# A change to a kernel

A Trainium2 kernel in Tile. Each change is traced through the code before it is run; then its result is given, and at the end why.

## The reference

~~~python
import numpy as np
import jax
import jax.numpy as jnp
def _softmax(x, axis=-1):
    return jax.nn.softmax(x, axis=axis)
def _gelu(x):
    return jax.nn.gelu(x, approximate=True)
def _silu(x):
    return jax.nn.silu(x)
def _sigmoid(x):
    return jax.nn.sigmoid(x)
def _layernorm(x, axis=-1, eps=1e-05):
    m = jnp.mean(x, axis=axis, keepdims=True)
    v = jnp.var(x, axis=axis, keepdims=True)
    return (x - m) / jnp.sqrt(v + eps)
def _scatter_add(tgt, idx, src, axis=0):
    return tgt.at[idx].add(src)
def _segment_sum(src, seg, n):
    return jax.ops.segment_sum(src, seg, n)
kernel_name = 'mk_cond_resid_d1_seqx_r4_8c6c49'
def setup_inputs(seed: int=0):
    np.random.seed(seed)
    _w = jnp.asarray
    def _rec_inputs():
        import jax
        import jax.numpy as jnp
        _rk = jax.random.key(seed)
        x = -0.0002928 + 1 * jax.random.normal(jax.random.fold_in(_rk, 1), (64, 64, 256), jnp.float32)
        _lenS = 64 - jax.random.randint(jax.random.fold_in(_rk, 7), (64,), 0, max(1, 64 // 4) + 1, jnp.int32)
        _lenS2 = 64 - jax.random.randint(jax.random.fold_in(_rk, 8), (64,), 0, max(1, 64 // 4) + 1, jnp.int32)
        cond_256 = -0.106481 + 1.03144 * jax.random.normal(jax.random.fold_in(_rk, 11), (64, 64), jnp.float32)
        return (x, cond_256)
    x, cond_256 = _rec_inputs()
    def _L0_cond_setup():
        import jax, jax.numpy as jnp
        import numpy as np
        TOP_K = 2
        EPS = 1e-06
        B, S, H, G, E, M = (2, 512, 256, 64, 8, 512)
        key = jax.random.key(seed)
        ks = jax.random.split(key, 16)
        s_h = 1.0 / np.sqrt(H)
        s_g = 1.0 / np.sqrt(G)
        s_m = 1.0 / np.sqrt(M)
        return {'x': jax.random.normal(ks[0], (B, S, H), jnp.float32), 'genre_embed': jax.random.normal(ks[1], (B, 1, G), jnp.float32), 'rms_w': jnp.ones((H,), jnp.float32), 'wg_W': jax.random.normal(ks[2], (H, E), jnp.float32) * s_h, 'wg_b': jnp.zeros((E,), jnp.float32), 'gg_W': jax.random.normal(ks[3], (G, E), jnp.float32) * s_g, 'gg_b': jnp.zeros((E,), jnp.float32), 'W1': jax.random.normal(ks[4], (E, H, M), jnp.float32) * s_h, 'b1': jnp.zeros((E, M), jnp.float32), 'W2': jax.random.normal(ks[5], (E, M, M), jnp.float32) * s_m, 'b2': jnp.zeros((E, M), jnp.float32), 'W3': jax.random.normal(ks[6], (E, M, H), jnp.float32) * s_m, 'b3': jnp.zeros((E, H), jnp.float32)}
    _L0_cond_all = _L0_cond_setup()
    _L0_cond_in = {k: v for k, v in _L0_cond_all.items() if k in ('rms_w', 'wg_W', 'wg_b', 'gg_W', 'gg_b', 'W1', 'b1', 'W2', 'b2', 'W3', 'b3')}
    del _L0_cond_all
    return {'x': x, 'cond_256': cond_256, 'L0_cond_rms_w': _L0_cond_in['rms_w'], 'L0_cond_wg_W': _L0_cond_in['wg_W'], 'L0_cond_wg_b': _L0_cond_in['wg_b'], 'L0_cond_gg_W': _L0_cond_in['gg_W'], 'L0_cond_gg_b': _L0_cond_in['gg_b'], 'L0_cond_W1': _L0_cond_in['W1'], 'L0_cond_b1': _L0_cond_in['b1'], 'L0_cond_W2': _L0_cond_in['W2'], 'L0_cond_b2': _L0_cond_in['b2'], 'L0_cond_W3': _L0_cond_in['W3'], 'L0_cond_b3': _L0_cond_in['b3']}
def reference(x, cond_256, L0_cond_rms_w, L0_cond_wg_W, L0_cond_wg_b, L0_cond_gg_W, L0_cond_gg_b, L0_cond_W1, L0_cond_b1, L0_cond_W2, L0_cond_b2, L0_cond_W3, L0_cond_b3):
    import jax
    import jax.numpy as jnp
    def _L0_cond_ref(x, genre_embed, rms_w, wg_W, wg_b, gg_W, gg_b, W1, b1, W2, b2, W3, b3):
        import jax, jax.numpy as jnp
        import numpy as np
        TOP_K = 2
        EPS = 1e-06
        E = W1.shape[0]
        var = jnp.mean(x * x, axis=-1, keepdims=True)
        xn = rms_w * (x * jax.lax.rsqrt(var + EPS))
        gate = xn @ wg_W + wg_b + (genre_embed @ gg_W + gg_b)
        gate_w = jax.nn.softmax(gate, axis=-1)
        topk_w, topk_i = jax.lax.top_k(gate_w, TOP_K)
        cw = jnp.sum(jax.nn.one_hot(topk_i, E, dtype=x.dtype) * topk_w[..., None], axis=-2)
        h1 = jax.nn.relu(jnp.einsum('bsh,ehm->bsem', x, W1) + b1)
        h2 = jax.nn.relu(jnp.einsum('bsem,emn->bsen', h1, W2) + b2)
        out_e = jnp.einsum('bsen,enh->bseh', h2, W3) + b3
        return jnp.einsum('bseh,bse->bsh', out_e, cw)
    x = x + _L0_cond_ref(x, cond_256[:, None, :], L0_cond_rms_w, L0_cond_wg_W, L0_cond_wg_b, L0_cond_gg_W, L0_cond_gg_b, L0_cond_W1, L0_cond_b1, L0_cond_W2, L0_cond_b2, L0_cond_W3, L0_cond_b3)
    return x
_drawn_inputs = setup_inputs
def setup_inputs(seed=0):
    import zlib
    import numpy as np
    out = dict(_drawn_inputs(seed))
    spreads = {'L0_cond_rms_w': (1.0, 0.2),
     'L0_cond_wg_b': (0.0, 0.1),
     'L0_cond_gg_b': (0.0, 0.1),
     'L0_cond_b1': (0.0, 0.32),
     'L0_cond_b2': (0.0, 0.1),
     'L0_cond_b3': (0.0, 0.1)}
    factors = {}
    for name, (base, spread) in spreads.items():
        noise = np.random.default_rng([zlib.crc32(name.encode()), seed]).standard_normal(out[name].shape)
        drawn = base * np.exp(spread * noise) if base else spread * noise
        out[name] = jnp.asarray(drawn.astype(out[name].dtype))
    for name, factor in factors.items():
        out[name] = (out[name] * factor).astype(out[name].dtype)
    return out
~~~

## The kernel

This version passes the check below. Parts that the changes do not touch are left out, as marked.

~~~python
from contextlib import ExitStack
import concourse.bass as bass
import concourse.tile as tile
from concourse import mybir
from concourse.bass import ts
from concourse.masks import make_identity
from concourse._compat import with_exitstack
F32 = mybir.dt.float32
F16 = mybir.dt.float16
I32 = mybir.dt.int32
AF = mybir.ActivationFunctionType
ALU = mybir.AluOpType
AX = mybir.AxisListType
# ... lines 14 to 16 left out
def kernel_body(
    ctx: ExitStack,
    tc: tile.TileContext,
    x: bass.AP,
    cond: bass.AP,
    rms_w: bass.AP,
    wg_W: bass.AP,
    wg_b: bass.AP,
    gg_W: bass.AP,
    gg_b: bass.AP,
    W1: bass.AP,
    b1: bass.AP,
    W2: bass.AP,
    b2: bass.AP,
    W3: bass.AP,
    b3: bass.AP,
    out: bass.AP,
):
    nc = tc.nc
    V = nc.vector
    P = 128
    B, S, H = x.shape
    G = cond.shape[1]
    E, _, M = W1.shape
    NT = B * S
    NI = NT // P
    TPB = 4
    NG = NI // TPB
    HC = H // P
    MC = M // P
    REP = P // B
    TOPK = 2
    NA = 8
# ... lines 50 to 58 stand in the diff
    orows = out.rearrange("b s h -> (b s) h")
    xr = xrows.rearrange("(p i) h -> p i h", p=P)
    our = orows.rearrange("(p i) h -> p i h", p=P)
    cwdA = tc.dram_tile([NT, E], F32, name="cwdA")
    cwdR = tc.dram_tile([NT, E], F32, name="cwdR")
    const = ctx.enter_context(tc.tile_pool(name="const", bufs=1))
    wall = ctx.enter_context(tc.tile_pool(name="wall", bufs=1))
    psum = ctx.enter_context(tc.tile_pool(name="psum", bufs=1, space=bass.MemoryType.PSUM))
    PB = [psum.tile([P, 512], F32, tag=f"pb{k}", name=f"pb{k}") for k in range(8)]
    def buf(pool, shape, name, dt=F32):
        return pool.tile(shape, dt, tag=name, name=name)
    rings = {}
    def ring(pool, shape, tag, bufs, b, dt=F32):
        if tag not in rings:
            rings[tag] = [buf(pool, shape, f"{tag}_{k}", dt) for k in range(bufs)]
        return rings[tag][b % bufs]
    rwT = const.tile([P, HC], F32, name="rwT")
    nc.scalar.dma_start(rwT, rms_w.rearrange("(c p) -> p c", p=P))
    wg_in = const.tile([P, HC, E], F32, name="wg_in")
# ... lines 78 to 82 left out
    nc.scalar.dma_start(gg_sb[G : G + 1, :], gg_b.unsqueeze(0))
    nc.scalar.dma_start(gg_sb[G + 1 : G + 2, :], wg_b.unsqueeze(0))
    vecs = const.tile([2 * E * MC, P], F32, name="vecs")
    b3_sb = const.tile([P, E, H], F32, name="b3_sb")
    w1a = wall.tile([P, E, HC, M], F32, name="w1a")
    w2a = wall.tile([P, E, MC, M], F32, name="w2a")
    w3a = wall.tile([P, E, MC, H], F32, name="w3a")
    big = wall.tile([P, NG - GA, TPB, H], F32, name="big")
    bigf = big.rearrange("p j k h -> p (j k h)")
    hid = wall.tile([P, 4, MC, BT], F32, name="hid")
    ident = const.tile([P, P], F32, name="ident")
    make_identity(nc, ident)
    ones = const.tile([P, P], F32, name="ones")
    nc.gpsimd.memset(ones, 1.0)
    tri = const.tile([P, P], F32, name="tri")
    nc.gpsimd.affine_select(
        out=tri, in_=ones, pattern=[[1, P]], compare_op=ALU.is_gt, fill=0.0, base=0, channel_multiplier=-1
    )
    seg = const.tile([P, E, NB], F32, name="seg")
    nc.gpsimd.memset(seg, 1.0)
    nc.gpsimd.memset(seg[:, :, 0:1], 0.0)
    segA = const.tile([P, E, NA], F32, name="segA")
    nc.gpsimd.memset(segA, 1.0)
    nc.gpsimd.memset(segA[:, :, 0:1], 0.0)
    segT = const.tile([P, NB, E], F32, name="segT")
    nc.gpsimd.memset(segT, 1.0)
    nc.gpsimd.memset(segT[:, :, 0:1], 0.0)
# ... lines 110 to 116 stand in the diff
    nc.gpsimd.iota(toka, [[1, NA]], base=-OFFA, channel_multiplier=NI, allow_small_or_imprecise_dtypes=True)
    tokc = const.tile([P, NI], F32, name="tokc")
    nc.gpsimd.iota(tokc, [[1, NI]], base=-NT // 2, channel_multiplier=NI, allow_small_or_imprecise_dtypes=True)
    tokv = const.tile([P, NI], F32, name="tokv")
    tok16 = const.tile([P, NI], F16, name="tok16")
    idxA = const.tile([P, E], I32, name="idxA")
    idxR = const.tile([P, NREST], I32, name="idxR")
    ebt = const.tile([P, NREST], I32, name="ebt")
    nex = const.tile([P, 1], I32, name="nex")
    vT = const.tile([P, 2, E, MC], F32, name="vT")
    xin = [big[:, j % (NG - GA)] for j in range(NG)]
    def load_x(j):
        nc.sync.dma_start(xin[j], xr[:, ts(j, TPB), :])
    gx = ctx.enter_context(tc.tile_pool(name="gx", bufs=1))
    def t2(name, n, dt=F32):
        return buf(gx, [P, n], name, dt)
    def t3(name, n):
        return buf(gx, [P, n, E], name)
    def te(name, dt=F32):
        return buf(gx, [P, E], name, dt)
    cw8B = t3("cw8B", NI)
    warm, ggate = te("warm"), te("ggate")
    wg_sb = buf(gx, [P, HC, 32], "wg_sb")
    condT = buf(gx, [G + 2, B, REP], "condT")
    ss = t2("ss", NI)
    graw = t3("graw", NI)
    gTs = buf(gx, [P, TPB * P], "gTs")
    ohA = buf(gx, [P, P, GC], "hotA", F16)
    sqs = {"A": buf(gx, [P, H], "sqA", F16), "V": buf(gx, [P, H], "sqV", F16)}
    TB = [PB[k] for k in (0, 1, 2, 5)]
    def squares(i, eng):
        xi = xin[i // TPB][:, i % TPB, :]
        if eng == "A":
            nc.scalar.activation(sqs[eng], xi, AF.Square, accum_out=ss[:, i : i + 1])
        else:
            V.tensor_tensor_reduce(sqs[eng], xi, xi, 1.0, 0.0, ALU.mult, ALU.add, ss[:, i : i + 1])
    def turn(j, c, n, eng):
        turn_pe(j, c, n)
        turn_copy(n, eng)
    def turn_pe(j, c, n):
        for k in range(TPB):
            nc.tensor.transpose(TB[n][:, ts(k, P)], xin[j][:, k, ts(c, P)], ident)
    def turn_copy(n, eng):
        tp, xTc = TB[n], hid[:, n].rearrange("p c t -> p (c t)")
        if eng == "V":
            V.tensor_copy(xTc, tp)
        else:
            nc.scalar.copy(xTc, tp)
    def gates(c, bufs, bank=PB[3], q0=0):
        for q, n in enumerate(bufs, q0):
            nc.tensor.matmul(
                bank[32 * q : 32 * q + 32, :],
                lhsT=wg_sb[:, c, :],
                rhs=hid[:, n].rearrange("p c t -> p (c t)"),
                start=(c == 0),
                stop=(c == HC - 1),
            )
    def upright(nq, bank=PB[3], dst=PB[4], copied=False):
        R = 32 * nq
        if not copied:
            nc.scalar.copy(gTs[0:R, :], bank[0:R, :])
        gtp = dst[:, 0 : TPB * R].rearrange("p (k r) -> p k r", k=TPB)
        for k in range(TPB):
            nc.tensor.transpose(gtp[:, k], gTs[0:R, ts(k, P)], ident[0:R, 0:R])
        return gtp.rearrange("p k (q e) -> p q k e", q=nq)[:, :, :, 0:E]
    def busy(n):
        for _ in range(n):
            nc.tensor.transpose(PB[6][:, 256 : 256 + P], ident, ident)
    class Part:
        def __init__(self, z, i0, i1):
            self.i0, self.i1, self.n, self.z = i0, i1, i1 - i0, z
            n = self.n
            self.t = {a: t2(f"{a}{z}", n) for a in ("var", "root", "y", "t", "rstd", "m1", "m2", "den", "d2")}
            self.gate, self.w = t3(f"gate{z}", n), t3(f"w{z}", n)
            self.oh, self.pr = (buf(gx, [P, TOPK, n, E], f"{a}{z}") for a in ("oh", "pr"))
            self.inc = buf(gx, [P, E, n], f"inc{z}")
            self.seg = segA if z == "A" else seg
            self.off = PB[6][:, 448 : 448 + 2 * E].rearrange("p (a e) -> p a e", a=2)
            self.cw8 = cw8B[:, i0:i1, :] if z == "B" else t3("cw8A", n)
        def over_e(self, t):
            return t.unsqueeze(2).to_broadcast([P, self.n, E])
        def over_i(self, t):
            return t.unsqueeze(1).to_broadcast([P, self.n, E])
        def root(self):
            V.tensor_scalar(self.t["var"], ss[:, self.i0 : self.i1], 1.0 / H, EPS, ALU.mult, ALU.add)
            nc.scalar.activation(self.t["root"], self.t["var"], AF.Sqrt)
        def norm(self):
            var, root, y, t, rstd = (self.t[a] for a in ("var", "root", "y", "t", "rstd"))
            V.reciprocal(y, root)
            V.tensor_tensor(t, var, y, ALU.mult)
            V.tensor_tensor(t, t, y, ALU.mult)
            V.tensor_scalar(t, t, -0.5, 1.5, ALU.mult, ALU.add)
            V.tensor_tensor(rstd, y, t, ALU.mult)
        def choose(self, raw):
            m1, m2 = self.t["m1"], self.t["m2"]
            gate, left, rstd = self.gate, self.pr[:, 0], self.t["rstd"]
            nth = self.pr[:, 1]
            if raw is None:
                V.tensor_tensor(gate, graw[:, self.i0 : self.i1, :], self.over_e(rstd), ALU.mult)
            else:
                q = raw.shape[1]
                V.tensor_tensor(
                    gate.rearrange("p (q k) e -> p q k e", q=q),
                    raw,
                    self.over_e(rstd).rearrange("p (q k) e -> p q k e", q=q),
                    ALU.mult,
                )
            yield
            V.tensor_tensor(gate, gate, self.over_i(ggate), ALU.add)
            yield
            for k, (g, m) in enumerate(((gate, m1), (left, m2))):
                sc = self.oh[:, k]
                V.tensor_reduce(m, g, AX.X, ALU.max)
                yield
                if k == 0:
                    nc.gpsimd.tensor_tensor(self.w, gate, self.over_e(m1), ALU.subtract)
                V.tensor_tensor(sc, g, self.over_e(m), ALU.is_equal)
                yield
                V.tensor_tensor_scan(
# ... lines 236 to 239 left out
                    ALU.mult,
                    ALU.add,
                )
                yield
                V.scalar_tensor_tensor(sc, nth, 1.0, sc, ALU.is_equal, ALU.mult)
                yield
                if k == 0:
                    V.scalar_tensor_tensor(left, sc, -BIG, gate, ALU.mult, ALU.add)
                    yield
        def count(self):
            mask = self.pr[:, 1].rearrange("p i e -> p (i e)").rearrange("p (e i) -> p e i", e=E)
            V.tensor_tensor(mask.rearrange("p e i -> p i e"), self.oh[:, 0], self.oh[:, 1], ALU.add)
            V.tensor_tensor_scan(
                self.inc.rearrange("p e i -> p (e i)"),
# ... lines 254 to 256 left out
                ALU.mult,
                ALU.add,
            )
        def totals(self):
            cnt = self.inc[:, :, self.n - 1]
            nc.tensor.matmul(self.off[:, 0, :], lhsT=tri, rhs=cnt, start=True, stop=True)
            nc.tensor.matmul(self.off[:, 1, :], lhsT=ones, rhs=cnt, start=True, stop=True)
        def pick(self, dst, vals):
            V.tensor_tensor(self.pr, vals.unsqueeze(1).to_broadcast([P, TOPK, self.n, E]), self.oh, ALU.mult)
            with nc.allow_low_precision(reason="one term of the sum is not 0, and ranks are exact"):
                V.tensor_reduce(dst, self.pr, AX.X, ALU.add)
        def exps(self):
            d2 = self.t["d2"]
            nc.scalar.activation(self.w, self.w, AF.Exp)
            V.tensor_tensor(d2, self.t["m2"], self.t["m1"], ALU.subtract)
            nc.scalar.activation(d2, d2, AF.Exp)
        def weights(self):
            den, d2 = self.t["den"], self.t["d2"]
            V.tensor_reduce(den, self.w, AX.X, ALU.add)
            V.reciprocal(den, den)
            V.tensor_tensor(d2, d2, den, ALU.mult)
        def spread(self, cwd, cw8, i0):
            nc.gpsimd.tensor_tensor(self.cw8, self.oh[:, 0], self.over_e(self.t["den"]), ALU.mult)
            nc.gpsimd.tensor_tensor(self.w, self.oh[:, 1], self.over_e(self.t["d2"]), ALU.mult)
            nc.gpsimd.tensor_tensor(self.cw8, self.cw8, self.w, ALU.add)
            nc.gpsimd.dma_start(cwd.rearrange("(p i) e -> p i e", p=P)[:, i0 : i0 + cw8.shape[1], :], cw8)
    pA, pB = Part("A", 0, NA), Part("B", NA, NI)
    lo16A = t2("lo16A", GC, F16)
    mvA = buf(gx, [P, GC, E], "mvA", F16)
# ... lines 286 to 292 stand in the diff
    def first_part():
        nc.scalar.activation(warm, ones[:, 0:E], AF.Sqrt)
        V.memset(wg_sb, 0.0)
        V.memset(condT[G : G + 2, :, :], 1.0)
        nc.gpsimd.memset(cw8B, 0.0)
        nc.gpsimd.dma_start(cwdA.rearrange("(p i) e -> p i e", p=P)[:, NA:NI, :], cw8B[:, NA:NI, :])
        for j in range(NG - GA):
            nc.sync.dma_start(xin[j], xr[:, ts(j, TPB), :])
        nc.sync.dma_start(vecs[0 : E * MC, :], b1.rearrange("e (c p) -> (e c) p", p=P))
        nc.sync.dma_start(vecs[E * MC : 2 * E * MC, :], b2.rearrange("e (c p) -> (e c) p", p=P))
        busy(26)
        cps = PB[6][0:G, 0:B]
        nc.tensor.transpose(cps, cond_sb, ident[:B, :B])
        for c in range(HC):
            V.tensor_scalar(wg_sb[:, c, 0:E], wg_in[:, c, :], rwT[:, c : c + 1], None, ALU.mult)
        for q in range(REP):
            V.tensor_copy(condT[0:G, :, q], cps)
        turn(0, 0, 0, "V")
        turn(0, 1, 1, "A")
        gps = PB[6][:, 64 : 64 + E]
        nc.tensor.matmul(gps, lhsT=condT.rearrange("g b r -> g (b r)"), rhs=gg_sb, start=True, stop=True)
        for i in range(TPB):
            squares(i, "VVAA"[i])
        turn(1, 0, 2, "V")
        turn(1, 1, 3, "A")
        for i in range(TPB):
            squares(TPB + i, "VVAA"[i])
        V.tensor_copy(ggate, gps)
        for q in range(GA):
            for c in range(HC):
                gates(c, (2 * q + c,), q0=q)
        pA.root()
        pA.norm()
        raw = upright(GA)
        for j in range(NG - GA, NG):
            nc.sync.dma_start(xin[j], xr[:, ts(j, TPB), :])
        load_weights(0)
        load_weights(1)
        fills.append(nc.sync.dma_start(our[:, 0:NA, :], xr[:, 0:NA, :]))
        load_weights(2)
        nc.sync.dma_start(b3_sb, b3.unsqueeze(0).to_broadcast([P, E, H]))
        for e in range(3, E):
            load_weights(e)
        sA = iter(range(NA, NA + 10))
        def some(n):
            for _ in range(n):
                squares(next(sA), "A")
        some(2)
        for q in range(4):
            turn(GA + q, 0, q, "A")
        gates(0, range(4))
        some(2)
        for _ in pA.choose(raw):
            pass
        pA.count()
        pA.totals()
        V.tensor_tensor(
            mvA.rearrange("p (k i) e -> p k i e", k=TOPK),
            pA.oh,
            toka.unsqueeze(1).unsqueeze(3).to_broadcast([P, TOPK, NA, E]),
            ALU.mult,
        )
        for q in range(4):
            turn(GA + q, 1, q, "A")
        slot = pA.gate
        V.scalar_tensor_tensor(
            slot, pA.inc.rearrange("p e i -> p i e"), -1.0, pA.over_i(pA.off[:, 0, :]), ALU.add, ALU.add
        )
        pA.pick(lo16A.rearrange("p (k i) -> p k i", k=TOPK), slot)
        tabA = PB[7][:, 0:E]
        GH = GC // 2
        for g0 in range(0, GC, GH):
            hs = slice(g0, g0 + GH)
            V.tensor_tensor(
                ohA[:, :, hs], iotx[:, :, hs], lo16A[:, hs].unsqueeze(1).to_broadcast([P, P, GH]), ALU.is_equal
# ... lines 368 to 372 left out
        V.tensor_scalar(sa[:, 0:E], tabA, 0.0, float(NT), ALU.is_equal, ALU.mult)
        V.scalar_tensor_tensor(idxA, tabA, float(OFFA), sa[:, 0:E], ALU.add, ALU.add)
        V.tensor_copy(totA, pA.off[:, 1, :])
        return some
    def second_part(some):
        j0 = GA + 4
        nc.scalar.copy(gTs, PB[3])
        for q in range(2):
            turn_pe(j0 + q, 0, q)
        raw = upright(4, copied=True)
        vps = PB[6][:, 384 : 384 + 2 * E * MC]
        nc.tensor.transpose(vps, vecs, ident[: 2 * E * MC, : 2 * E * MC])
        for i in range(NA + 10, NI - 4):
            if i == NI - 8:
                V.tensor_copy(vT.rearrange("p l e c -> p (l e c)"), vps)
            squares(i, "V")
        for q in range(2):
            turn_copy(q, "A")
        nc.scalar.copy(graw[:, NA : NA + 4 * TPB, :].rearrange("p (q k) e -> p q k e", q=4), raw)
        for q in range(2):
            turn(j0 + q, 1, 2 + q, "A")
# ... lines 394 to 400 stand in the diff
    def table(c=NCH):
        while mms and mms[0][2] < (c + 1) * GC:
            lo, hi, g = mms.pop(0)
            nc.tensor.matmul(PB[7][:, 0:NREST], lhsT=lo, rhs=hi, start=(g == 0), stop=(g == TOPK * NI - 1))
    def rest():
        pB.root()
        pA.exps()
        yield 300
        pB.norm()
        yield 1400
        pA.weights()
        pA.spread(cwdA, pA.cw8, 0)
        yield 600
        for _ in pB.choose(None):
            yield 420
        pB.count()
# ... lines 417 to 448 stand in the diff
        lo16, hi16 = t2("lo16", N2, F16), t2("hi16", N2, F16)
        V.tensor_copy(sli, slf)
        V.tensor_scalar(sub, sli, P - 1, None, ALU.bitwise_and)
        V.tensor_copy(lo16, sub)
        V.tensor_scalar(sli, sli, P.bit_length() - 1, None, ALU.arith_shift_right)
        V.tensor_copy(hi16, sli)
        yield 1000
        tab = PB[7][:, 0:NREST]
        LW, HW = P * GC // 2, NREST * GC // 2
        for c in range(NCH):
            cols = slice(c * GC, (c + 1) * GC)
            b0 = HW + (c % 3) * (LW + HW)
            ohh = bigf[:, 0:HW].bitcast(F16).rearrange("p (t g) -> p t g", g=GC)
            ohl = bigf[:, b0 : b0 + LW].bitcast(F16).rearrange("p (r g) -> p r g", g=GC)
            ohv = bigf[:, b0 + LW : b0 + LW + HW].bitcast(F16).rearrange("p (g t) -> p g t", g=GC)
            if c >= 3:
                table(c - 3)
            V.tensor_tensor(ohl, iotx, lo16[:, cols].unsqueeze(1).to_broadcast([P, P, GC]), ALU.is_equal)
            yield 1250
            V.tensor_tensor(
                ohh, iotx[:, 0:NREST, :], hi16[:, cols].unsqueeze(1).to_broadcast([P, NREST, GC]), ALU.is_equal
            )
            yield 750
            i0 = c * GC % NI
            V.tensor_tensor(
                ohv,
                ohh.rearrange("p t g -> p g t"),
                tok16[:, i0 : i0 + GC].unsqueeze(2).to_broadcast([P, GC, NREST]),
                ALU.mult,
            )
            for g in range(GC):
                mms.append((ohl[:, :, g], ohv[:, g, :], c * GC + g))
            yield 1300
        yield None
        table()
        V.tensor_scalar(sa, tab, 0.0, -1.0, ALU.is_gt, ALU.mult)
# ... lines 485 to 492 stand in the diff
        yield 800
# ... lines 494 to 515 stand in the diff
        nc.gpsimd.indirect_dma_start(
            out=dst,
            out_offset=None,
            in_=src,
            in_offset=bass.IndirectOffsetOnAxis(ap=index(b), axis=0),
# ... lines 521 to 700 stand in the diff
                c = next(other, None)
# ... lines 702 to 734 stand in the diff
        for d, old in zip(kept, state):
            d.clear()
# ... lines 737 to 744 stand in the diff
]
_OUTS = [((64, 64, 256), "float32")]
def kernel(**inputs):
    import numpy as _np
    import concourse.bacc as _bacc
    import concourse.tile as _tile
    from concourse import mybir as _mybir
    from concourse.bass_utils import run_bass_kernel_spmd as _run
    nc = _bacc.Bacc("TRN2", target_bir_lowering=False, num_devices=1)
    arrays, args = {}, []
    for name in _INS:
        a = _np.ascontiguousarray(inputs[name])
        arrays[f"in_{name}_dram"] = a
        args.append(nc.dram_tensor(f"in_{name}_dram", a.shape, _mybir.dt.from_np(a.dtype), kind="ExternalInput").ap())
    for i, (shape, dtype) in enumerate(_OUTS):
        dt = _mybir.dt.from_np(_np.dtype(dtype))
        args.append(nc.dram_tensor(f"out_{i}_dram", shape, dt, kind="ExternalOutput").ap())
# ... lines 762 to 766 left out
~~~

## The check

Each version is built for the chip and then run in the instruction-level simulator with its race detector on. The run must end, and the outputs must be finite and agree with the reference within bounds. A version can fail by a data race, a semaphore race, a deadlock, NaN or inf, wrong values, a read of memory that it has not written, or a refusal by the build. The simulator fills memory that was never written with NaN and refuses most reads of bytes that still belong to an earlier tile. Tile gives a tile its slot at its first write; tiles of one tag take their slots in the order in which the code first writes them, while other ready work may be reordered; a deadlock over slots is found when the kernel is built.

## Change 1, to the kernel above

~~~diff
--- before.py
+++ after.py
@@ -50,9 +50,11 @@
     GA = NA // TPB
     NB = NI - NA
     BT = 128
+    SQ = 32
     NPAIR = NT * TOPK
     NREST = (NPAIR - TOPK * BT + E * (BT - 1)) // BT
     NSURE = (NPAIR - E * BT) // BT
+    NPAIRED = (NSURE - E) // 2
     GC = 16
     NCH = TOPK * NI // GC
     xrows = x.rearrange("b s h -> (b s) h")
@@ -110,7 +112,7 @@
     iotx = const.tile([P, P, GC], F16, name="iotx")
     nc.gpsimd.iota(iotx, [[1, P], [0, GC]], base=0, channel_multiplier=0, allow_small_or_imprecise_dtypes=True)
     iot = const.tile([P, NREST], F32, name="iot")
-    nc.gpsimd.iota(iot, [[1, NREST]], base=0, channel_multiplier=0, allow_small_or_imprecise_dtypes=True)
+    nc.gpsimd.iota(iot, [[BT, NREST]], base=0, channel_multiplier=0, allow_small_or_imprecise_dtypes=True)
     OFFA = NT // 2 - 4
     assert OFFA % NI >= NA
     toka = const.tile([P, NA], F32, name="toka")
@@ -286,7 +288,7 @@
     totA = te("totA")
     sa, sb = t2("sa", NREST), t2("sb", NREST)
     def load_weights(e):
-        nc.sync.dma_start(w1a[:, e], W1[e].rearrange("(c p) m -> p c m", p=P))
+        nc.sync.dma_start(w1a[:, e], W1[e].rearrange("(p c) m -> p c m", c=HC))
         nc.sync.dma_start(w2a[:, e], W2[e].rearrange("(c p) n -> p c n", p=P))
         nc.sync.dma_start(w3a[:, e], W3[e].rearrange("(c p) h -> p c h", p=P))
     fills = []
@@ -394,7 +396,10 @@
         some(3)
         for c in range(HC):
             gates(c, (2 * c, 2 * c + 1), PB[7])
-        busy(4)
+        busy(2)
+        for i in range(NI - 4, NI):
+            squares(i, "V")
+        transpose_x(0)
         raw = upright(2, PB[7], PB[6])
         nc.scalar.copy(graw[:, j0 * TPB : NI, :].rearrange("p (q k) e -> p q k e", q=2), raw)
     mms = []
@@ -417,32 +422,53 @@
         yield 1100
         yield None
         pB.totals()
-        more, mm, nbf, endb, base, offs = (te(a) for a in ("more", "mm", "nbf", "endb", "base", "offs"))
-        nb_i = te("nb_i", I32)
+        more, mm, two, one, base, endp, ends, endt, delta, offs = (
+            te(a) for a in ("more", "mm", "two", "one", "base", "endp", "ends", "endt", "delta", "offs")
+        )
+        nb_i, np_i = te("nb_i", I32), te("np_i", I32)
         V.tensor_scalar(more, totA, float(-BT), 0.0, ALU.add, ALU.max)
         V.tensor_tensor(mm, more, pB.off[:, 1, :], ALU.add)
         V.tensor_scalar(nb_i, mm, float(BT - 1), None, ALU.add)
         V.tensor_scalar(nb_i, nb_i, BT.bit_length() - 1, None, ALU.arith_shift_right)
-        V.tensor_copy(nbf, nb_i)
-        V.tensor_tensor_scan(endb, ones[:, 0:E], nbf, 0.0, ALU.mult, ALU.add)
-        V.tensor_scalar(nex, endb[:, E - 1 : E], float(-NSURE), None, ALU.add)
-        V.tensor_tensor(base, endb, nbf, ALU.subtract)
-        V.tensor_scalar(base, base, float(BT), None, ALU.mult)
+        V.tensor_scalar(np_i, nb_i, 0x7FFFFFFE, None, ALU.bitwise_and)
+        V.tensor_copy(one, nb_i)
+        V.tensor_copy(two, np_i)
+        V.tensor_tensor(one, one, two, ALU.subtract)
+        V.tensor_scalar(two, two, float(BT), None, ALU.mult)
+        V.tensor_tensor_scan(endp, ones[:, 0:E], two, 0.0, ALU.mult, ALU.add)
+        V.tensor_scalar(one, one, float(BT), None, ALU.mult)
+        V.tensor_tensor(base, endp, two, ALU.subtract)
+        V.tensor_tensor_scan(ends, ones[:, 0:E], one, 0.0, ALU.mult, ALU.add)
         V.tensor_tensor(offs, base, more, ALU.add)
+        yield 2600
+        V.tensor_scalar(endt, ends, endp[:, E - 1 : E], None, ALU.add)
         V.scalar_tensor_tensor(offs, pB.off[:, 0, :], -1.0, offs, ALU.add, ALU.add)
-        yield 2200
-        slot = pB.gate
-        V.tensor_tensor(slot, pB.inc.rearrange("p e i -> p i e"), pB.over_i(offs), ALU.add)
+        V.tensor_tensor(delta, endt, one, ALU.subtract)
+        V.tensor_tensor(delta, delta, endp, ALU.subtract)
+        V.tensor_scalar(nex, endt[:, E - 1 : E], 1.0 / BT, float(-NSURE), ALU.mult, ALU.add)
+        yield 900
+        def place(part):
+            slot, odd = part.gate, part.pr[:, 0]
+            V.tensor_tensor(odd, slot, part.over_i(endp), ALU.is_ge)
+            yield 400
+            V.tensor_tensor(odd, odd, part.over_i(delta), ALU.mult)
+            yield 400
+            V.tensor_tensor(slot, slot, odd, ALU.add)
+            yield 400
+        V.tensor_tensor(pB.gate, pB.inc.rearrange("p e i -> p i e"), pB.over_i(offs), ALU.add)
         yield 500
-        sl, rk, low = (buf(gx, [P, TOPK, m], a) for a, m in (("sl", NI), ("rk", NA), ("low", NA)))
-        pB.pick(sl[:, :, NA:NI], slot)
+        yield from place(pB)
+        sl, low = (buf(gx, [P, TOPK, m], a) for a, m in (("sl", NI), ("low", NA)))
+        pB.pick(sl[:, :, NA:NI], pB.gate)
         yield 1200
-        pA.pick(sl[:, :, 0:NA], pA.over_i(base))
-        V.tensor_copy(rk, lo16A.rearrange("p (k i) -> p k i", k=TOPK))
-        V.scalar_tensor_tensor(sl[:, :, 0:NA], rk, float(-BT), sl[:, :, 0:NA], ALU.add, ALU.add)
-        V.tensor_scalar(low, rk, float(BT), float(-4 * NPAIR), ALU.is_lt, ALU.mult)
+        V.scalar_tensor_tensor(pA.gate, pA.gate, float(-BT), pA.over_i(base), ALU.add, ALU.add)
+        yield from place(pA)
+        pA.pick(sl[:, :, 0:NA], pA.gate)
+        V.tensor_scalar(
+            low, lo16A.rearrange("p (k i) -> p k i", k=TOPK), float(BT), float(-4 * NPAIR), ALU.is_lt, ALU.mult
+        )
         V.tensor_tensor(sl[:, :, 0:NA], sl[:, :, 0:NA], low, ALU.add)
-        yield 1200
+        yield 1000
         slf = sl.rearrange("p k i -> p (k i)")
         N2 = TOPK * NI
         sli, sub = t2("sli", N2, I32), t2("sub", N2, I32)
@@ -485,8 +511,8 @@
         V.scalar_tensor_tensor(sa, tab, float(NT // 2), sa, ALU.add, ALU.add)
         V.tensor_scalar(sb, tab, 0.0, float(NT), ALU.is_equal, ALU.mult)
         V.tensor_tensor(idxR, sa, sb, ALU.add)
-        gather(E)
-        gather(E + 1)
+        for b in range(E, E + 4):
+            gather(b)
         pB.exps()
         yield 1000
         pB.weights()
@@ -494,22 +520,32 @@
         yield None
         nc.gpsimd.tensor_copy(cw8B[:, 0:NA, :], pA.cw8)
         pB.spread(cwdR, cw8B, 0)
-        ebf = t2("ebf", NREST)
+        eb, eb2 = sa, sb
         ebc = gTs[:, 0 : NREST * (E - 1)].rearrange("p (t e) -> p t e", e=E - 1)
-        V.tensor_tensor(
-            ebc,
-            iot.unsqueeze(2).to_broadcast([P, NREST, E - 1]),
-            endb[:, 0 : E - 1].unsqueeze(1).to_broadcast([P, NREST, E - 1]),
-            ALU.is_ge,
-        )
-        yield 750
-        V.tensor_reduce(ebf, ebc, AX.X, ALU.add)
-        V.tensor_copy(ebt, ebf)
-        yield 950
+        for dst, end in ((eb, endp), (eb2, endt)):
+            V.tensor_tensor(
+                ebc,
+                iot.unsqueeze(2).to_broadcast([P, NREST, E - 1]),
+                end[:, 0 : E - 1].unsqueeze(1).to_broadcast([P, NREST, E - 1]),
+                ALU.is_ge,
+            )
+            yield 750
+            V.tensor_reduce(dst, ebc, AX.X, ALU.add)
+            yield 750
+        V.tensor_tensor(eb, eb, eb2, ALU.add)
+        V.tensor_scalar(eb2, iot, endp[:, E - 1 : E], float(1 - E), ALU.is_ge, ALU.mult)
+        V.tensor_tensor(ebt, eb, eb2, ALU.add)
+        yield 600
     run = ctx.enter_context(tc.tile_pool(name="run", bufs=1))
-    ww, xT, h1s, h2s, ex, cgs = {}, {}, {}, {}, {}, {}
+    ww, ex, cgs = {}, {}, {}
     adds = []
-    written = [True]
+    FIRST = E + NPAIRED
+    def tiles(u):
+        if u < E:
+            return [u]
+        if u < FIRST:
+            return [E + 2 * (u - E), E + 2 * (u - E) + 1]
+        return [E + 2 * NPAIRED + u - FIRST]
     def index(b):
         return idxA[:, b : b + 1] if b < E else idxR[:, b - E : b - E + 1]
     def fetch(dst, src, b):
@@ -521,180 +557,222 @@
             bounds_check=NT - 1,
             oob_is_err=False,
         )
+    xgR = bigf[:, NG * TPB * H - GA * TPB * H - 4 * H :].rearrange("p (s h) -> p s h", h=H)
+    def rows(b):
+        return ring(run, [P, H], "xg", 3, b) if b < E else xgR[:, (b + 1) % 4, :]
     def gather(b):
-        g = ring(run, [P, H], "xg", 3, b)
-        fetch(g, xrows, b)
-    def gather_cw(b):
-        cg = cgs[b] = ring(run, [P, E], "cg", 3, b)
-        fetch(cg, (cwdA if b < E else cwdR)[:, :], b)
-    def transpose_x(b):
-        g = rings["xg"][b % 3]
-        tp = PB[4][:, 0 : HC * BT].rearrange("p (c t) -> p c t", c=HC)
-        for c in range(HC):
-            nc.tensor.transpose(tp[:, c, :], g[:, ts(c, P)], ident)
-        xTb = ring(run, [P, HC, BT], "xTb", 2, b)
-        V.tensor_copy(xTb, tp)
-        xT[b] = xTb
+        fetch(rows(b), xrows, b)
+    def gather_cw(u):
+        for b in tiles(u):
+            cg = cgs[b] = ring(run, [P, E], "cg", 4, b)
+            fetch(cg, (cwdA if b < E else cwdR)[:, :], b)
+    xT = buf(run, [P, HC, 2, BT], "xT")
+    shs = gTs.rearrange("p (s k f) -> p s k f", s=2, k=P // SQ)
+    scr = [tc.dram_tile([P, H], F32, name=f"scr{k}") for k in range(4)]
+    def stow(u):
+        for b in tiles(u):
+            nc.sync.dma_start(scr[b % 4][:, :], rows(b))
+    def shuffle(u):
+        for b in tiles(u):
+            for g in range(P // SQ):
+                nc.sync.dma_start(
+                    shs[ts(g, SQ), b % 2],
+                    scr[b % 4].rearrange("(k b) (g f) -> g b k f", b=SQ, f=HC * SQ)[g],
+                )
+    def transpose_x(u):
+        if u > E:
+            for b in tiles(u):
+                V.transpose(
+                    xT[:, :, b % 2, :].rearrange("p c (k b) -> p k c b", b=SQ),
+                    shs[:, b % 2].rearrange("p k (a c) -> p k c a", a=SQ),
+                )
+            return
+        bs = tiles(u)
+        w = len(bs)
+        tp = PB[4][:, 0 : HC * w * BT].rearrange("p (c s t) -> p c s t", c=HC, s=w)
+        for k, b in enumerate(bs):
+            g = rows(b).rearrange("p (r c) -> p c r", c=HC)
+            for c in range(HC):
+                nc.tensor.transpose(tp[:, c, k, :], g[:, c], ident)
+        nc.scalar.copy(xT[:, :, bs[0] % 2 : bs[0] % 2 + w, :], tp)
     st1 = bigf[:, 0 : HC * M].rearrange("p (c m) -> p c m", c=HC)
     st3 = bigf[:, HC * M : HC * M + MC * H].rearrange("p (c h) -> p c h", c=MC)
-    st2 = bigf[:, HC * M + MC * H :].rearrange("p (s c m) -> p s c m", s=2, c=MC)
-    def stage_1(b):
-        if b < E:
-            ww[b] = [w1a[:, b], vT[:, :, b, :], w2a[:, b], w3a[:, b]]
+    st2 = bigf[:, HC * M + MC * H : HC * M + MC * H + MC * M].rearrange("p (c m) -> p c m", c=MC)
+    hids = hid.rearrange("p a c t -> p (a c t)").rearrange("p (l c t) -> p l c t", l=2, c=MC)
+    def stage_1(u):
+        if u < E:
+            ww[u] = [w1a[:, u], vT[:, :, u, :], w2a[:, u], w3a[:, u]]
             return
-        loads, (e,) = nc.values_load_multi_w_load_instructions(
+        b = tiles(u)[0]
+        _, (e,) = nc.values_load_multi_w_load_instructions(
             ebt[0:1, b - E : b - E + 1],
             engines=[mybir.EngineType.DVE],
             min_val=0,
             max_val=E - 1,
             skip_runtime_bounds_check_because="a count of E - 1 comparisons",
         )
-        if not written[0]:
-            for ld in loads:
-                tc.keep_in_program_order(ld)
-        e = ex[b] = bass.ds(e, 1)
-        w1 = st1
-        bb = ring(run, [P, 2, MC], "bb", 3, b)
-        V.tensor_copy(w1, w1a[:, e].rearrange("p e c m -> p (e c) m"))
+        e = ex[u] = bass.ds(e, 1)
+        bb = ring(run, [P, 2, MC], "bb", 3, u)
         V.tensor_copy(bb.unsqueeze(2), vT[:, :, e])
-        ww[b] = [w1, bb, None, None]
-    def stage_2(b):
-        if b < E:
-            return
-        w2 = st2[:, b % 2]
-        V.tensor_copy(w2, w2a[:, ex[b]].rearrange("p e c m -> p (e c) m"))
-        ww[b][2] = w2
-    def stage_3(b):
-        cg = cgs.pop(b)
-        bc = ring(run, [P, H], "bc", 2, b)
-        if b < E:
-            cw, b3e = cg[:, b : b + 1], b3_sb[:, b, :]
-        else:
-            e = ex.pop(b)
-            w3 = st3
-            V.tensor_copy(w3, w3a[:, e].rearrange("p e c m -> p (e c) m"))
-            ww[b][3] = w3
-            cw = ring(run, [P, 1], "cw", 3, b)
-            V.tensor_copy(cw, cg[:, e])
-            b3e = b3_sb[:, e].rearrange("p e h -> p (e h)")
-        V.tensor_scalar(bc, b3e, cw, None, ALU.mult)
-        ww[b] += [cw, bc]
-    def layer1(b):
-        w1, bb = ww[b][0:2]
-        xTb = xT.pop(b)
-        h1 = hid[:, b % 2]
+        V.tensor_copy(st1, w1a[:, e].rearrange("p e c m -> p (e c) m"))
+        ww[u] = [st1, bb, st2, st3]
+    def stage_2(u):
+        if u >= E:
+            V.tensor_copy(st2, w2a[:, ex[u]].rearrange("p e c m -> p (e c) m"))
+    def stage_3(u):
+        if u >= E:
+            V.tensor_copy(st3, w3a[:, ex[u]].rearrange("p e c m -> p (e c) m"))
+    def scaled(u, eng="V"):
+        cws = []
+        for b in tiles(u):
+            cg = cgs.pop(b)
+            bc = ring(run, [P, H], "bc", 2, b)
+            if u < E:
+                cw, b3e = cg[:, u : u + 1], b3_sb[:, u, :]
+            else:
+                cw = ring(run, [P, 1], "cw", 4, b)
+                V.tensor_copy(cw, cg[:, ex[u]])
+                b3e = b3_sb[:, ex[u]].rearrange("p e h -> p (e h)")
+            if eng == "V":
+                V.tensor_scalar(bc, b3e, cw, None, ALU.mult)
+            else:
+                nc.scalar.mul(bc, b3e, cw)
+            cws.append((cw, bc))
+        ex.pop(u, None)
+        ww[u].append(cws)
+    def layer1(u):
+        w1, bb = ww[u][0:2]
+        bs = tiles(u)
+        w = len(bs)
+        cols = xT[:, :, bs[0] % 2 : bs[0] % 2 + w, :].rearrange("p c s t -> p c (s t)")
         for m in range(MC):
-            ph = PB[m][:, 0:BT]
+            ph = PB[m][:, 0 : w * BT]
             for c in range(HC):
                 nc.tensor.matmul(
-                    ph, lhsT=w1[:, c, ts(m, P)], rhs=xTb[:, c, :], start=(c == 0), stop=(c == HC - 1)
+                    ph, lhsT=w1[:, c, ts(m, P)], rhs=cols[:, c, :], start=(c == 0), stop=(c == HC - 1)
                 )
-            nc.scalar.activation(h1[:, m, :], ph, AF.Relu, bias=bb[:, 0, m : m + 1])
-        h1s[b] = h1
-    def layer2(b):
-        _, bb, w2 = ww[b][0:3]
-        h1 = h1s.pop(b)
-        h2 = hid[:, 2 + b % 2]
+            nc.scalar.activation(hids[:, 0, m, 0 : w * BT], ph, AF.Relu, bias=bb[:, 0, m : m + 1])
+    def layer2(u):
+        _, bb, w2 = ww[u][0:3]
+        w = len(tiles(u))
         for n in range(MC):
-            ph = PB[n][:, 0:BT]
+            ph = PB[n][:, 2 * BT : (2 + w) * BT]
             for m in range(MC):
                 nc.tensor.matmul(
-                    ph, lhsT=w2[:, m, ts(n, P)], rhs=h1[:, m, :], start=(m == 0), stop=(m == MC - 1)
+                    ph, lhsT=w2[:, m, ts(n, P)], rhs=hids[:, 0, m, 0 : w * BT], start=(m == 0), stop=(m == MC - 1)
                 )
-            nc.scalar.activation(h2[:, n, :], ph, AF.Relu, bias=bb[:, 1, n : n + 1])
-        h2s[b] = h2
-    def layer3(b):
-        w3, cw, bc = ww.pop(b)[3:6]
-        h2 = h2s.pop(b)
-        y = ring(run, [P, H], "y", 2, b)
-        po = PB[5][:, 0:H]
-        for n in range(MC):
-            nc.tensor.matmul(po, lhsT=h2[:, n, :], rhs=w3[:, n, :], start=(n == 0), stop=(n == MC - 1))
-        V.scalar_tensor_tensor(y, po, cw, bc, ALU.mult, ALU.add)
-        add = nc.gpsimd.indirect_dma_start(
-            out=orows,
-            out_offset=bass.IndirectOffsetOnAxis(ap=index(b), axis=0),
-            in_=y,
-            in_offset=None,
-            bounds_check=NT - 1,
-            oob_is_err=False,
-            compute_op=ALU.add,
-        )
-        if b < E:
-            for f in fills[1:]:
-                tc.declare_no_dep(add.ins, f.ins, reason="the first E tiles hold tokens of the first part alone")
-        behind = [adds[-1]] if adds else [fills[0]]
-        if b == E:
-            behind += fills[1:]
-        for a in behind:
-            tc.add_manual_dep(
-                add.ins,
-                a.ins.name,
-                mybir.DependencyInfo(mybir.DependencyClass.Sync, mybir.DependencyReason.DATA),
-                reason="a token's row is read and written back",
+            nc.scalar.activation(hids[:, 1, n, 0 : w * BT], ph, AF.Relu, bias=bb[:, 1, n : n + 1])
+    def layer3(u):
+        w3 = ww[u][3]
+        for k, b in enumerate(tiles(u)):
+            po = PB[5][:, ts(b % 2, H)]
+            for n in range(MC):
+                nc.tensor.matmul(
+                    po, lhsT=hids[:, 1, n, ts(k, BT)], rhs=w3[:, n, :], start=(n == 0), stop=(n == MC - 1)
+                )
+    def give(u):
+        cws = ww.pop(u)[4]
+        for b, (cw, bc) in zip(tiles(u), cws):
+            y = ring(run, [P, H], "y", 2, b)
+            V.scalar_tensor_tensor(y, PB[5][:, ts(b % 2, H)], cw, bc, ALU.mult, ALU.add)
+            add = nc.gpsimd.indirect_dma_start(
+                out=orows,
+                out_offset=bass.IndirectOffsetOnAxis(ap=index(b), axis=0),
+                in_=y,
+                in_offset=None,
+                bounds_check=NT - 1,
+                oob_is_err=False,
+                compute_op=ALU.add,
             )
-        adds.append(add)
+            if b < E:
+                for f in fills[1:]:
+                    tc.declare_no_dep(add.ins, f.ins, reason="the first E tiles hold tokens of the first part alone")
+            behind = [adds[-1]] if adds else [fills[0]]
+            if b == E:
+                behind += fills[1:]
+            for a in behind:
+                tc.add_manual_dep(
+                    add.ins,
+                    a.ins.name,
+                    mybir.DependencyInfo(mybir.DependencyClass.Sync, mybir.DependencyReason.DATA),
+                    reason="a token's row is read and written back",
+                )
+            adds.append(add)
     NF = 4
-    def head_step(s, more):
-        if s + 3 < E:
-            gather(s + 3)
-        if s == 1:
+    def head_step(u, more):
+        if u + 3 < E:
+            gather(u + 3)
+        if u == 1:
             gather_cw(0)
-        layer1(s)
-        more(1900)
-        transpose_x(s + 1)
-        stage_1(s + 1)
-        if s >= 1:
-            layer2(s - 1)
+        layer1(u)
+        more(3200)
+        transpose_x(u + 1)
+        stage_1(u + 1)
+        if u >= 1:
+            layer3(u - 1)
         table()
-        more(0 if s == 0 else 2800 if s == 1 else 4200)
-        if s >= 2:
-            stage_3(s - 2)
-            layer3(s - 2)
-        if s >= 1:
-            gather_cw(s)
-        if s >= E - 1 - NF:
-            i = NA + (s - (E - 1 - NF)) * (NB // NF)
+        layer2(u)
+        more(3200)
+        if u >= 1:
+            scaled(u - 1, "A")
+            give(u - 1)
+            gather_cw(u)
+        if u >= E - 1 - NF:
+            i = NA + (u - (E - 1 - NF)) * (NB // NF)
             fills.append(nc.sync.dma_start(our[:, i : i + NB // NF, :], xr[:, i : i + NB // NF, :]))
-    def step(s, last):
-        if s + 3 < max(last, SURE + 1):
-            gather(s + 3)
-        if s < last:
-            layer1(s)
-        if s + 1 < last:
-            transpose_x(s + 1)
-            stage_1(s + 1)
-        ends = last - 1 <= s <= last
-        if s == E - 1:
-            stage_3(s - 2)
-        if ends:
-            layer3(s - 2)
-            stage_3(s - 1)
-        if s <= last:
-            layer2(s - 1)
-        if s + 1 < last:
-            stage_2(s + 1)
-        if not ends:
-            layer3(s - 2)
-            if s < last:
-                stage_3(s - 1)
-        if s < last:
-            gather_cw(s)
-    SURE = E + NSURE
-    CUT = SURE - 2
+    def ahead(u, last):
+        vs = [u + 2] if u + 2 <= FIRST + 1 else []
+        if u + 3 >= FIRST + 2:
+            vs.append(u + 3)
+        return [v for v in vs if v > E + 1 and v < last]
+    def step(u, last, open_end=False):
+        for v in ahead(u, last + 2 * open_end):
+            for b in tiles(v):
+                gather(b)
+        far = E < u + 2 < last + open_end
+        if far:
+            stow(u + 2)
+        if u < last:
+            layer1(u)
+            stage_2(u)
+        if u + 1 < last:
+            gather_cw(u + 1)
+        if u >= 1:
+            scaled(u - 1)
+        if u + 1 < last:
+            stage_1(u + 1)
+            if u + 1 > E:
+                transpose_x(u + 1)
+        if far:
+            shuffle(u + 2)
+        layer3(u - 1)
+        give(u - 1)
+        if u + 1 == E:
+            transpose_x(u + 1)
+        if u < last:
+            stage_3(u)
+            layer2(u)
+    SURE = FIRST + NSURE - 2 * NPAIRED
+    CUT = SURE - 1
     for k in range(3):
         nc.gpsimd.memset(ring(run, [P, H], "xg", 3, k), 0.0)
-        nc.gpsimd.memset(ring(run, [P, E], "cg", 3, k), 0.0)
+    for k in range(4):
+        nc.gpsimd.memset(ring(run, [P, E], "cg", 4, k), 0.0)
     V.tensor_scalar(tokv, tokc, 0.0, None, ALU.is_ge)
     V.tensor_tensor(tokv, tokv, tokc, ALU.add)
     V.tensor_copy(tok16, tokv)
+    ENGS = (
+        mybir.EngineType.SP,
+        mybir.EngineType.PE,
+        mybir.EngineType.DVE,
+        mybir.EngineType.Activation,
+        mybir.EngineType.Pool,
+    )
     with tc.manual_schedule():
         some = first_part()
         for b in range(3):
             gather(b)
         second_part(some)
-        for i in range(NI - 4, NI):
-            squares(i, "V")
         other = rest()
         def routing(ns):
             while ns > 0:
@@ -702,33 +780,25 @@
                 if c is None:
                     break
                 ns -= c
-        busy(16)
         routing(100)
         stage_1(0)
-        transpose_x(0)
-        for s in range(E - 1):
-            head_step(s, routing)
+        for u in range(E - 1):
+            head_step(u, routing)
         for _ in other:
             pass
-        step(E - 1, SURE)
-    ENGS = (mybir.EngineType.PE, mybir.EngineType.DVE, mybir.EngineType.Activation, mybir.EngineType.Pool)
-    written[0] = False
-    for s in range(E, CUT - 2):
-        step(s, SURE)
-    written[0] = True
-    with tc.manual_schedule():
-        for s in range(CUT - 2, CUT):
-            if s == CUT - 2:
+        gather_cw(E - 1)
+        for u in range(E - 1, CUT):
+            if u == CUT - 2:
                 _, (nextra,) = nc.values_load_multi_w_load_instructions(
                     nex[0:1, 0:1],
                     min_val=0,
                     max_val=NREST - NSURE,
                     skip_runtime_bounds_check_because="the tiles behind the first E are NSURE to NREST",
                 )
-            else:
+            elif u == CUT - 1:
                 tc.switch_hint({e: nextra for e in ENGS}, NREST - NSURE + 1, "tail")
-            step(s, SURE)
-    kept = (ww, xT, h1s, h2s, ex, cgs)
+            step(u, SURE, True)
+    kept = (ww, ex, cgs)
     state = [{k: list(v) if isinstance(v, list) else v for k, v in d.items()} for d in kept]
     done = list(adds)
     for k in tc.Switch(nextra, NREST - NSURE + 1, hint="tail"):
@@ -737,8 +807,8 @@
             d.update({b: list(v) if isinstance(v, list) else v for b, v in old.items()})
         adds[:] = done
         with tc.manual_schedule():
-            for s in range(CUT, SURE + k + 2):
-                step(s, SURE + k)
+            for u in range(CUT, SURE + k + 1):
+                step(u, SURE + k)
 _INS = [
     "x", "cond_256", "L0_cond_rms_w", "L0_cond_wg_W", "L0_cond_wg_b", "L0_cond_gg_W", "L0_cond_gg_b",
     "L0_cond_W1", "L0_cond_b1", "L0_cond_W2", "L0_cond_b2", "L0_cond_W3", "L0_cond_b3",
~~~

### Trace

1. Hunks in order.
   - Constants: `SQ = 32`, `NPAIRED`. `iot` now steps by `BT`. `load_weights` interleaves W1 rows by `(p c)`.
   - `second_part`: `busy(2)`, the last squares and `transpose_x(0)` move in (PB[4], `xT`).
   - `rest`: the slot arithmetic is rebuilt with `endp`, `endt`, `delta` and `place`; four tiles are gathered ahead; `ebt` comes from two comparisons in `gTs`.
   - Units: `tiles(u)`, `xgR` in the tail of `bigf`, the `cg` ring of 4, `scr` in DRAM, `shs` in `gTs`, one `xT`, `st2` reduced to one slot, `hids`.
   - `layer1/2/3`, `scaled`, `give`, `head_step`, `ahead`, `step` and the loop bounds are rewritten.

2. Sizes. NT=4096, NI=32, HC=2, MC=4, E=8, NPAIR=8192. NREST = 8952//128 = 69 and NSURE = 7168//128 = 56. NPAIRED = 24, FIRST = 32, SURE = 32+56-48 = 40, CUT = 39. Sum of floor(nb/2) is at least (56-8)/2 = 24, so the first 48 tiles behind E are truly pairs of one expert. `tiles(8)`=[8,9], `tiles(31)`=[54,55], `tiles(32)`=[56]. These agree.

3. Slot arithmetic. Does `place` put the odd tile correctly? A slot at or past `endp` gains `endt - one - endp`, which moves rank `two + r` to `endt - one + r`. Where `one` is 0 no slot reaches `endp`. For A, `pA.gate` still holds the rank from `first_part`; it gains `base - 128`, and ranks below 128 stay below `base`, then lose 32768 by `low`. `ebt`: in the paired region `endt` counts 0; past `endp[7]` the first count is 7 and `float(1 - E)` removes it. `nex` is a whole number of tiles minus 56. The mask `0x7FFFFFFE` meets `bitwise_and`, where the Trainium skill's DVE scalar-operand page says an immediate is a raw 32-bit pattern. The arithmetic holds.

4. W1 order. `w1a[p,c]` is row 2p+c. On the PE path `"p (r c) -> p c r"` puts feature 2r+c on partition r. On the DVE path partition 32g+b holds, at k and f, token 32k+b and feature 64g+f. The 32×32 block transpose over `a` gives partition 32g+a, column 32k+b, feature 64g+2a+c = 2(32g+a)+c. Both match.

5. `bigf` overlap. `xgR` starts at 8192-2048-1024 = 5120 and ends at 6144, 4 slots; `st2` ends at 4096. The hot matrices: HW=552, LW=1024, so the third `ohv` runs 4728 to 5280 and meets `xgR` slot 0, taken by tile 11. The gather of tile 11 follows `idxR`, which needs `table()` and thus every matmul on `ohv`. Unmemset rows for padded indices hold x values or pairs of finite fp16 token numbers; read as fp32 they are finite, and their scatter is out of bounds and dropped. This closes.

6. `xgR` reuse. Step 8 gathers unit 10 (tiles 12, 13, slots 1, 2); those slots were read by `transpose_x(8)` in step 7. Unit 9 (10, 11: slots 3, 0) is stowed in step 7. Singles: step 30 gathers unit 32, step 31 units 33 and 34, step 32 unit 35; each once. At u=38, `last + 2` = 42 admits unit 41, tile 65, inside 76. No slot is taken too early.

7. `shs` and `xT`. In step u, for u + 1 > E, `transpose_x(u + 1)` is written before `shuffle(u + 2)`, and `layer1(u)` before either. The `ebc` use of `gTs` ends in `rest`, before step 7. Closed by program order.

8. Weight slots. `stage_1(u+1)` follows `layer1(u)`; `stage_2(u)` follows `layer2(u-1)` of the previous step; `stage_3(u)` follows `layer3(u-1)`. `ex[u]` is popped only by `scaled(u)` in step u+1. PB[m] carries layer 1 in columns 0:256 and layer 2 in 256:512; each group is finished before the other's `start` in the same bank, and a start clears bits, not data, by the Trainium skill's PSUM page. These close.

9. `cg` ring. `gather_cw(u)` stores `cgs[b] = ring(run, [P, E], "cg", 4, b)`, a persistent buffer number b%4. `scaled` does `cg = cgs.pop(b)` and reads `cg[:, ex[u]]`. Are four buffers enough for the order in `step`?
   - The order there is `if u + 1 < last: gather_cw(u + 1)` and only then `if u >= 1: scaled(u - 1)`.
   - Before the loop: `gather_cw(E - 1)`, tile 7, cg_3.
   - u=7: `gather_cw(8)` fills cg_0 and cg_1; `scaled(6)` reads cg_2, tile 6. Correct.
   - u=8: `gather_cw(9)` fills cg_2 (tile 10) and cg_3 (tile 11). Then `scaled(7)` pops `cgs[7]`, which is cg_3, now holding rows of tile 11.
   - u=9: `gather_cw(10)` fills cg_0 and cg_1 with tiles 12 and 13. Then `scaled(8)` pops tiles 8 and 9, the same cg_0 and cg_1.
   - Middle, u=20: unit 21 is tiles 34, 35 (cg_2, cg_3); `scaled(19)` needs tiles 30, 31, also cg_2 and cg_3.
   - Singles, u=36: `gather_cw(37)` is tile 61, cg_1; `scaled(35)` needs tile 59, cg_3. Here four are enough.
   So every paired unit, and tile 7, takes its weights from the unit two further on.

10. Does something save it? The dictionary keeps only the buffer, not its contents; nothing copies `cw` out before `scaled`. The buffers are made once per slot, so no new slot comes from Tile. The gather is written before the read, so the read is ordered after it: no race and no cycle, only the newer bytes. Tile 7 reads column 7 of `cwdR` rows whose tokens were routed to expert `ebt[3]`, mostly 0 in column 7. Tile 8's tokens get the gate weights of tile 12's tokens.

11. Effect. `give` computes `po * cw + b3 * cw` with that `cw`, finite and wrong, and adds it into `orows` at tile 8's indices. This covers some 48 of roughly 70 rest tiles. The gate weights of a second token differ by a large fraction, and are 0 where tile b+4 belongs to the next expert and its token did not choose this one.

12. Remaining places. `head_step` calls `scaled(u - 1, "A")` before `gather_cw(u)`, so the first seven tiles are served properly. The Switch branch with k=0 runs u=39 and 40: layer 1 and 2 of unit 39, then `scaled(39)` and `give(39)`; the units close. SBUF growth is about 200 bytes against the 340 bytes of `rk` and `ebf` removed. `nc.scalar.mul` with a [P,1] operand is a scale that ACTIVATE takes.

13. Weighing. The `cg` overwrite is met on every schedule, by program order, and gives finite but wrong weights; nothing found earlier stops the build or the run. The forecast is wrong values, with the bitwise mask as a lesser doubt of the same outcome.

Verdict before the run: it gives wrong values (chance of passing: 5 in 100).

### Result

The version gave wrong values.

~~~text
output 0 (64, 64, 256): relative error 1.955e-01 (under 2e-2 is asked for); farthest at (11, 38, 81): -0.017879735678434372 for -2.318281412124634
~~~

## Trying a fix

Step 9 found this fault: `step` writes `gather_cw(u + 1)` before `scaled(u - 1)` over four `cg` buffers. The finite relative error 1.955e-01 fits it; at (11, 38, 81) the first number printed is -0.0179 and the second -2.318. Reading first suffices: only units u and u + 1 stay live.

~~~diff
--- before.py
+++ after.py
@@ -736,8 +736,8 @@
             layer1(u)
             stage_2(u)
+        if u >= 1:
+            scaled(u - 1)
         if u + 1 < last:
             gather_cw(u + 1)
-        if u >= 1:
-            scaled(u - 1)
         if u + 1 < last:
             stage_1(u + 1)
~~~

At u=8 `scaled(7)` now reads cg_3 before `gather_cw(9)` fills it; at u=9 tiles 8 and 9 are read before tiles 12 and 13 arrive. Only tiles of units u and u + 1 then stay live, at most four buffers. No tile is added, and `ex[u - 1]` is still present. `bc` and `cw` keep their order. A second fault could still hide, with the mask `0x7FFFFFFE` or the block transpose the likeliest, but the traced arithmetic holds. Chance of passing: 88 in 100.

The patched version gave wrong values.

~~~text
output 0 (64, 64, 256): relative error 3.669e-02 (under 2e-2 is asked for); farthest at (11, 38, 81): -0.05639347806572914 for -2.318281412124634
~~~

### A second try, on top of the first

The first repair fell short: step 9's overwrite is closed for `scaled`, but a later read of the same bytes remains. For a paired or single unit, `scaled` copies the weight into the `cw` ring. For `u < E` it keeps the view `cg[:, u : u + 1]`, which `give` reads. At u=8, `scaled(7)` keeps a view of cg_3, `gather_cw(9)` puts tile 11 there, and `give(7)` multiplies by it. Row 11*64+38 = 742 is partition 23, i=6, so part A. About 190 part A tokens precede it, some 47 per expert if even, so it likely sits in the first eight tiles. The value moved from -0.0179 to -0.0564 while the reference stayed -2.318. The gather has to follow `give(u - 1)`. Tile 6 escapes, because unit 8 takes cg_0 and cg_1. Moving the gather serves both forms of `cw`.

~~~diff
--- before.py
+++ after.py
@@ -739,6 +739,4 @@
             scaled(u - 1)
         if u + 1 < last:
-            gather_cw(u + 1)
-        if u + 1 < last:
             stage_1(u + 1)
             if u + 1 > E:
@@ -748,4 +746,6 @@
         layer3(u - 1)
         give(u - 1)
+        if u + 1 < last:
+            gather_cw(u + 1)
         if u + 1 == E:
             transpose_x(u + 1)
~~~

At u=8 both `scaled(7)` and `give(7)` now read cg_3 before tile 11 arrives. The rows of unit u + 1 are first needed by `scaled(u + 1)` in step u + 2, so the later gather is still early enough, in the Switch branches as well. No buffer is added, and the gather waits only on work written earlier, so no cycle forms. One wrong tile of about 64 fits the fall from 1.955e-01 to 3.669e-02, which leaves little room for a third fault. Chance of passing: 94 in 100.

The patched version passed the check.

The run confirms both reads: with the gather behind `give(u - 1)` the outputs pass; it was not run on a chip. The patch cures the fault and gives up prefetch lead. The first try's "Reading first suffices" is false, and so is "Only tiles of units u and u + 1 then stay live": tile 7's buffer is read again by `give(7)`, when u is 8. In the second, "has to follow `give(u - 1)`" is too strong: copying `cw` for `u < E` would also do.

## Why change 1 failed

Two rules decide the case, and both come from the code. A gather into a ring buffer must stand behind the last use of the tile it replaces; with two tiles a unit, four buffers hold two units, not three. That last use is not always `scaled`: for `u < E` the kept `cw` is a view of the buffer, so it lasts until `give`, while later units keep a copy. Program order puts each refill ahead of the late read, so no race is reported and the values are finite.

Before the change one tile was handled per step. In `step`, `layer3(s - 2)` and `stage_3(s - 1)` both ran ahead of `gather_cw(s)`, and that gather reused the buffer of tile s - 3, whose `layer3` had run a step earlier. Three buffers were thus enough for the view as well.

A chip would give wrong values too, because the program itself orders the overwrite before the read; not run.

The trace in hindsight. The forecast was right. Step 9 found the main fault and step 10 named tile 7, but neither saw that tile 7's weight is a view read once more by `give`; the first try's run showed it. Step 9 is false in "every paired unit, and tile 7, takes its weights from the unit two further on". At u=31 `gather_cw(32)` fetches only tile 56 (cg_0) and at u=32 `gather_cw(33)` only tile 57 (cg_1), so tile 53 (cg_1) and tiles 54 and 55 (cg_2, cg_3) keep their own weights. Step 11 repeats it in "some 48 of roughly 70 rest tiles": the damaged ones are tiles 8 to 52, 45 of at most 69, plus tile 7. The reason that step 12 gives for the first seven tiles covers only tiles 0 to 5: `scaled(6)` runs in `step`, at u=7, and tile 6 is right because `gather_cw(8)` fills cg_0 and cg_1, as step 9 says. The pass of the patched version, with the same slot arithmetic, settles the doubt about the `0x7FFFFFFE` mask in the simulator.

To carry over. When a change makes a step handle two tiles, or moves a prefetch ahead of the last reader, count the tiles live between a ring buffer's fill and its last read and compare that with the ring's depth. Follow views too: a slice kept for a later step is still a read of the buffer. Where Tile orders the accesses, a buffer kept by reference raises no race when program order overwrites it first.
